# Two-layer graph attention over sparse neighbour lists, with a dense path

A Trainium2 kernel in raw Bass, and a series of changes to it. Each change is traced through the code, then its result is given.

In `fast_path` the sync queue streams adjacency rows through the four slots of `ring`, ScalarE turns them into `sign`, the folded sums arrive in the two `K` banks, and VectorE takes keys from them and builds lists of up to `SLOTS` = 16 neighbours per row. Per block of `B` = 4 row tiles GPSIMD gathers rows of `inp` for the first layer (`neighbours`) and adds a mean for rows without neighbours (`mean`); for the second layer it gathers stored records from `tables[g]` into `E[g]` (`records`). Named semaphores order the engines, each gather adds 16 to one of them, and `Chain` makes an engine wait for its own previous instruction. The thirds and the groups of `Q` = 8 tiles make T a multiple of 24, and `EARLY` = 8 with `range(NB - EARLY, NQ)` keeps NB = T // 4 between 8 and 16, so T is 48, N 6144, `THIRD` 2048, NB 12 and NQ 6. The copy from `cols(W0, b)` into `hx_t` makes D equal to P = 128, so `REC` is 131.

## The inputs

The reference program's inputs, by name, type and shape:

~~~text
x: float32 [6144, 128]
adj: int32 [6144, 6144]
L0_gnn_input: float32 [6144, 128]
L0_gnn_weight: float32 [128, 128]
L1_gnn_W: float32 [128, 128]
L1_gnn_a: float32 [256, 1]
~~~

## The kernel

This version passes the check below. Parts that the changes do not touch are left out, as marked.

~~~python
import concourse.bass as bass
from concourse import mybir
import itertools
from contextlib import ExitStack
F32 = mybir.dt.float32
BF16 = mybir.dt.bfloat16
I32 = mybir.dt.int32
U32 = mybir.dt.uint32
U8 = mybir.dt.uint8
F8 = mybir.dt.float8e4
ALU = mybir.AluOpType
ACT = mybir.ActivationFunctionType
AX = mybir.AxisListType.X
P = 128
EPS = 1e-5
TEMPERATURE = 0.07
NEG_PAD = float(-2 ** 32 + 1)
NEG = -1000000000.0
THR = 0.0001
ALPHA = 0.2
RSQRT_SEED = float(0x5F3759DF)
LIMIT = 0
class Chain:
    def __init__(self, eng, sem):
        self.eng, self.sem, self.n = eng, sem, 0
    def __call__(self, ins):
        self.n += 1
        ins.then_inc(self.sem, 1)
        self.eng.wait_ge(self.sem, self.n)
    def step(self):
        self.n += 1
        self.eng.sem_inc(self.sem, 1)
        self.eng.wait_ge(self.sem, self.n)
    def reset(self):
        self.eng.sem_clear(self.sem)
        self.n = 0
# ... lines 37 to 44 left out
def dense_path(nc, x, adj, inp, w0, w1, a, out):
    N, D = x.shape
    T = N // P
    C = 512
    NC = N // C
    Q = C // P
# ... lines 51 to 54 left out
    with ExitStack() as ctx:
        def sb(name, shape, dt=F32):
            return ctx.enter_context(nc.sbuf_tensor("d_" + name, shape, dt))
        def sem(name):
            return ctx.enter_context(nc.semaphore("d_" + name))
# ... lines 60 to 94 left out
        def pb(name):
            return ctx.enter_context(nc.psum_tensor("d_" + name, [P, C], F32))
# ... lines 97 to 105 left out
            def _(sp):
                sp.dma_start(x_all[:], x_v).then_inc(loaded, 16)
                sp.dma_start(values[:], inp_v).then_inc(loaded, 16)
                sp.dma_start(w_sb[:, 0, :], w0).then_inc(loaded, 16)
                sp.dma_start(w_sb[:, 1, :], w1).then_inc(loaded, 16)
                sp.dma_start(a_sb[:], a_v, allow_slow_non_contiguous=True).then_inc(loaded, 16)
                sp.wait_ge(loaded, 80)
            @block.gpsimd
            def _(pool):
                pool.memset(ident[:], 0.0).then_inc(ident_z, 1)
                pool.memset(ones[:], 1.0).then_inc(ones_r, 1)
                pool.memset(zero_c[:], 0.0)
                pool.wait_ge(ident_z, 1)
                pool.affine_select(out=ident[:], in_=ident[:], compare_op=ALU.not_equal, fill=1.0, base=0,
                                   pattern=[[-1, P]], channel_multiplier=1).then_inc(ident_r, 1)
            @block.vector
            def _(dve):
                dve.wait_ge(loaded, 80)
                dve.wait_ge(ones_r, 1)
                nc.vector.tensor_scalar(a_dst_b[:], ones[:], a_sb[:, 1:2], None, ALU.mult).then_inc(bcast_r, 1)
            @block.scalar
            def _(act):
                act.wait_ge(ident_r, 1)
            @block.tensor
            def _(pe):
                pe.wait_ge(ident_r, 1)
# ... lines 132 to 141 left out
            def _(sp):
                sp.sem_inc(key_turned, 1)
                with sp.Fori(0, T) as t:
                    sp.wait_ge(key_turned, t + 1)
                    sp.dma_start(key_in[:], inp_v[:, t, :]).then_inc(key_loaded, 16)
            @block.tensor
            def _(pe):
                pe.wait_ge(ident_r, 1)
                pe.sem_inc(key_kept, 1)
                with pe.Fori(0, T) as t:
                    pe.wait_ge(key_loaded, t * 16 + 16)
                    pe.wait_ge(key_kept, t + 1)
                    nc.tensor.transpose(tp_ps[0][:, 0:P], key_in[:], ident[:]).then_inc(key_turned, 1)
            @block.scalar
            def _(act):
                with act.Fori(0, T) as t:
                    act.wait_ge(key_turned, t + 2)
                    nc.scalar.copy(keys_t[:, bass.ds(t * P, P)], tp_ps[0][:, 0:P]).then_inc(key_kept, 1)
        def attention(layer):
            def lsem(name):
                return sem(f"{name}{layer}")
# ... lines 163 to 170 left out
            with nc.Block() as block:
                @block.sync
                def _(sp):
                    sp.sem_inc(adj_used, 1)
                    with sp.Fori(0, T) as t:
                        sp.wait_ge(adj_used, t + 1)
                        sp.dma_start(adj_sb[:], adj[bass.ds(t * P, P), :]).then_inc(adj_loaded, 16)
                @block.gpsimd
                def _(pool):
                    pool.sem_inc(mixed, 1)
                    with pool.Fori(0, T) as t:
                        pool.wait_ge(mixed, t + 1)
                        pool.sem_inc(pool_step, 1)
                        pool.wait_ge(pool_step, 1)
                        pool.memset(scores[:], NEG if layer else NEG_PAD).then_inc(filled, 1)
                        pool.sem_clear(pool_step)
                @block.vector
                def _(dve):
                    link = Chain(dve, chain)
                    with dve.Fori(0, T) as t:
# ... lines 191 to 238 left out
                        else:
                            link(nc.vector.scalar_tensor_tensor(z[:], out_ps[:, 0:D], factor[:], values[:, t, :],
                                                                ALU.mult, ALU.add))
                            nc.vector.tensor_scalar(zneg[:], z[:], 0.0, None, ALU.min).then_inc(z_r, 1)
                            link(nc.vector.tensor_scalar(z[:], z[:], 0.0, -1.0, ALU.max, ALU.add))
                            dve.wait_ge(e_r, t + 1)
# ... lines 245 to 249 left out
                def _(act):
                    with act.Fori(0, T) as t:
                        if layer == 0:
                            act.wait_ge(hid_turned, t + 1)
                            nc.scalar.copy(hid_t[:], sm_ps[:, 0:P]).then_inc(hid_kept, 1)
                            act.wait_ge(proj_r, t + 1)
                            nc.scalar.copy(proj_t[:], sm_ps[:, P:2 * P]).then_inc(proj_kept, 1)
                        act.wait_ge(centred, t + 1)
                        nc.scalar.activation(scores[:], scores[:], ACT.Exp, bias=zero_c[:],
                                             scale=1.0 if layer else 1.0 / TEMPERATURE,
                                             accum_out=row_sum[:]).then_inc(exp_r, 1)
                        for c in range(NC):
                            act.wait_ge(turned, t * NC + (c + 1))
                            nc.scalar.copy(p_t[:, c % 2, :], tp_ps[c % 2][:]).then_inc(turned_kept, 1)
                        if layer:
                            act.wait_ge(z_r, t + 1)
                            nc.scalar.activation(zneg[:], zneg[:], ACT.Exp, bias=zero_c[:], scale=1.0).then_inc(e_r, 1)
                @block.tensor
                def _(pe):
                    def mix(c):
                        for q in range(Q):
                            k = c * Q + q
                            last = nc.tensor.matmul(out_ps[:, 0:D], p_t[:, c % 2, q * P:(q + 1) * P], values[:, k, :],
                                                    start=(k == 0), stop=(k == T - 1))
                        return last
                    pe.sem_inc(row_done, 1)
                    with pe.Fori(0, T) as t:
                        if layer == 0:
                            pe.wait_ge(hid_r, t + 1)
                            nc.tensor.transpose(sm_ps[:, 0:P], hid[:], ident[:]).then_inc(hid_turned, 1)
                            pe.wait_ge(hid_kept, t + 1)
                            nc.tensor.matmul(sm_ps[:, P:2 * P], w_sb[:, 0, :], hid_t[:],
                                             start=True, stop=True).then_inc(proj_r, 1)
                            pe.wait_ge(proj_kept, t + 1)
                            for c in range(NC):
                                if c >= 2:
                                    pe.wait_ge(score_used, t * NC + (c - 1))
                                nc.tensor.matmul(sc_ps[c % 2][:], proj_t[:], keys_t[:, c * C:(c + 1) * C],
                                                 start=True, stop=True).then_inc(score_r, 1)
                            pe.wait_ge(exp_r, t + 1)
                        else:
                            pe.wait_ge(weights_r, t + 1)
                        pe.wait_ge(row_done, t + 1)
                        for c in range(NC):
                            if c >= 2:
                                pe.wait_ge(turned_kept, t * NC + (c - 1))
                            for q in range(Q):
                                k = c * Q + q
                                last = nc.tensor.transpose(tp_ps[c % 2][:, q * P:(q + 1) * P],
                                                           scores[:, k * P:(k + 1) * P], ident[:])
                            last.then_inc(turned, 1)
                            if c:
                                pe.wait_ge(turned_kept, t * NC + c)
                                mix(c - 1).then_inc(mixed_part, 1)
                        pe.wait_ge(turned_kept, t * NC + NC)
                        mix(NC - 1).then_inc(mixed, 1)
# ... lines 306 to 311 left out
        with nc.Block() as block:
            @block.vector
            def _(dve):
                link = Chain(dve, chain)
                with dve.Fori(0, T) as t:
                    layer_norm_relu(link, x_all[:, t, :]).then_inc(hid_r, 1)
                    dve.wait_ge(parts_r, t + 1)
                    link(nc.vector.tensor_scalar(col_valid[:, bass.ds(t * P, P)], out_ps[:, 0:P], 0.0, None,
                                                 ALU.not_equal))
                    dve.sem_inc(valid_kept, 1)
                    link.reset()
            @block.tensor
            def _(pe):
                pe.wait_ge(bcast_r, 1)
                pe.sem_inc(valid_kept, 1)
                with pe.Fori(0, T) as t:
                    pe.wait_ge(hid_r, t + 1)
                    nc.tensor.transpose(tp_ps[0][:, 0:P], hid[:], ident[:]).then_inc(hid_turned, 1)
                    pe.wait_ge(hid_kept, t + 1)
                    nc.tensor.matmul(tp_ps[1][:, 0:P], hid_t[:], w_sb[:, 1, :], start=True, stop=True)
                    nc.tensor.matmul(tp_ps[1][:, P:2 * P], w_sb[:, 1, :], hid_t[:], start=True,
                                     stop=True).then_inc(both_r, 1)
                    pe.wait_ge(both_kept, 2 * t + 2)
                    pe.wait_ge(valid_kept, t + 1)
                    nc.tensor.matmul(sm_ps[:, 0:P], a_dst_b[:], proj_t[:], start=True, stop=True)
                    nc.tensor.matmul(out_ps[:, 0:P], ones[:], proj_t[:], start=True, stop=True)
                    nc.tensor.matmul(sm_ps[:, 2 * P:2 * P + 1], proj_t[:], a_sb[:, 0:1], start=True,
                                     stop=True).then_inc(parts_r, 1)
            @block.scalar
            def _(act):
                with act.Fori(0, T) as t:
                    act.wait_ge(hid_turned, t + 1)
                    nc.scalar.copy(hid_t[:], tp_ps[0][:, 0:P]).then_inc(hid_kept, 1)
                    act.wait_ge(both_r, t + 1)
                    nc.scalar.copy(values[:, t, :], tp_ps[1][:, 0:P]).then_inc(both_kept, 1)
                    nc.scalar.copy(proj_t[:], tp_ps[1][:, P:2 * P]).then_inc(both_kept, 1)
                    act.wait_ge(parts_r, t + 1)
                    nc.scalar.copy(keys_t[:, bass.ds(t * P, P)], sm_ps[:, 0:P]).then_inc(parts_kept, 1)
                    nc.scalar.copy(src_all[:, bass.ds(t, 1)], sm_ps[:, 2 * P:2 * P + 1]).then_inc(parts_kept, 1)
                    act.wait_ge(parts_kept, 2 * t + 2)
        attention(1)
        stored = sem("stored")
        with nc.Block() as block:
            @block.sync
            def _(sp):
                sp.dma_start(out_v, x_all[:]).then_inc(stored, 16)
                sp.wait_ge(stored, 16)
def fast_path(nc, x, adj, inp, w0, w1, a, out, overflow):
    N, D = x.shape
    T = N // P
    B = 4
    SIZES = [B] * (T // B)
    PART = 16
    NB = len(SIZES)
    FROM = [sum(SIZES[:b]) for b in range(NB)]
    FOLD = 512
    BLOCKS = N // FOLD
    G = 3
    THIRD = N // G
    TB = THIRD // FOLD
    RING = 4
    QUARTERS = 4
    NKEY = QUARTERS * 8
    LEVELS = 3
    SLOTS = 16
    BG = B * G
    LW = 2 * SLOTS + 1
    LP = LW + 1
    FEW = 4
    REC = D + 3
    BIAS_E = 127
    FAR = 1e30
    KEY_BITS = 9
    SMALL = 448
    PIECES = 3
    RW = PIECES * SLOTS
    GAP = 512.0
    Q = 8
    NQ = T // Q
    QG = Q * G
    PK = 3 * PIECES + 1
    inp_v = inp.rearrange("(p t) d -> p t d", p=P)
    a_v = a.rearrange("(k d) o -> d (k o)", k=2)
    tables = [nc.dram_tensor(f"table{g}", [THIRD, REC], F32, kind="Internal").ap() for g in range(G)]
    def rows_of(tensor, b, start=0):
        t0, size = FROM[b] - start, SIZES[b]
        return tensor[t0 * P:(t0 + size) * P, :].rearrange("(p j) d -> p j d", j=size)
    def table_of(b):
        g = FROM[b] * P // THIRD
        return rows_of(tables[g], b, g * THIRD // P)
    def last_of(g):
        return max(b for b in range(NB) if FROM[b] * P < (g + 1) * THIRD)
    ctx = ExitStack()
    with ctx:
        def sb(name, shape, dt=F32):
            return ctx.enter_context(nc.sbuf_tensor(name, shape, dt))
        def sem(name):
            return ctx.enter_context(nc.semaphore(name))
        def bank(name):
            return ctx.enter_context(nc.psum_tensor(name, [P, 512], F32))
# ... lines 412 to 417 left out
        E = [E0[:]] + [arena[:, i * T * REC:(i + 1) * T * REC].rearrange("p (t c) -> p t c", c=REC) for i in range(2)]
# ... lines 419 to 434 left out
        exp_i = sb("exp_i", [P, B * NKEY], I32)
        top_i = sb("top_i", [P, B * NKEY], I32)
        above = sb("above", [P, G, B, SLOTS])
        cum = sb("cum", [P, G + 1, B])
        deg = sb("deg", [P, B, G], BF16)
        over_rest = sb("over_rest", [P, B * NKEY])
        over_key = sb("over_key", [P, B * QUARTERS])
        over_list = sb("over_list", [P, B])
        over_end = sb("over_end", [P, BG])
        over = sb("over", [P, 4])
        over1 = sb("over1", [P, 1])
        below = sb("below", [P, BG, P], BF16)
        led = sb("led", [P, BG, LW])
        pick = sb("pick", [P, BG, 2, SLOTS])
        idx_f = sb("idx_f", [P, BG])
        X = sb("X", [P, 2, BG, D])
        mean_w = sb("mean_w", [P, B, D])
        g_r = sb("g_r", [P, B, D])
        g3 = sb("g3", [P, PIECES, B, D], BF16)
        hx = sb("hx", [P, B, D])
        hx_t = sb("hx_t", [P, B, P])
        hid = sb("hid", [P, B, D])
        hid_t = sb("hid_t", [P, B, P])
        RTp = sb("RTp", [P, BG, P])
        s_e = sb("s_e", [P, 2, BG])
        s_w = sb("s_w", [P, BG])
        s3 = sb("s3", [P, BG, PIECES], BF16)
        pick3 = sb("pick3", [P, BG, PIECES, SLOTS], BF16)
        sc = sb("sc", [P, B, SLOTS])
        ex = sb("ex", [P, B, SLOTS])
        mi = sb("mi", [P, B, 2])
# ... lines 466 to 506 left out
        K = [bank("K0"), bank("K1")]
        SA, SB = bank("SA"), bank("SB")
        G0, G1 = bank("G0"), bank("G1")
        W0, W1 = bank("W0"), bank("W1")
        def spread_bank(t):
            return [G0, G1, W0, G0][t]
        def one_hot_bank(k):
            return [G1, G0][k % 2]
# ... lines 515 to 538 left out
        take_r, rows2_r, cen2, ex2_r, pk_r, shares2_r, d2_r, exp2_e_r, RTp2_r, att2_r, z_r, e_r, out_r, out_stored = (
            sem(s) for s in ("take_r", "rows2_r", "cen2", "ex2_r", "pk_r", "shares2_r", "d2_r", "exp2_e_r", "RTp2_r",
                             "att2_r", "z_r", "e_r", "out_r", "out_stored"))
        def tiles(b):
            return bass.ds(FROM[b], SIZES[b])
        def edges(b):
            return bass.ds(FROM[b] * G, SIZES[b] * G)
        def wait(eng, s, value):
            if value > 0:
                eng.wait_ge(s, value)
        def x_of(b):
            return X_late if b == NB - 1 else X[:, b % 2]
        def att_of(b):
            return {NB - 2: K[1], NB - 1: K[0]}.get(b, W1)
        def small_of(b):
            return SA[:, SMALL:SMALL + 3 * SIZES[b]]
        def cols(bank_, b):
            return bank_[:, 0:SIZES[b] * D].rearrange("p (b m) -> p b m", m=D)
        def quads(bank_):
            return bank_[:].rearrange("p (b m) -> p b m", b=B)
        X_flat = X[:].rearrange("p q e d -> p (q e d)")
        def late(start):
            return X_flat[:, start:start + B * D].rearrange("p (b d) -> p b d", d=D)
# ... lines 562 to 578 left out
        RPARTS = [sum((SIZES[k] * G + 3) // 4 for k in range(b)) for b in range(NB + 1)]
        def parts_of(b):
            return RPARTS[b + 1] - RPARTS[b]
# ... lines 582 to 584 left out
        def halves(j):
            return [b for b in range(NB) if FROM[b] // B == j]
        def rows4(j):
            return bass.ds(j * B, B)
        def rows8(i):
            return bass.ds(i * Q, Q)
        def edges8(i):
            return bass.ds(i * QG, QG)
        with nc.Block() as block:
            @block.sync
            def _(sp):
                def store(b):
                    sp.wait_ge(rec_r, b + 1)
                    sp.dma_start(table_of(b), hs[:, b % 2, 0:SIZES[b], :]).then_inc(table_stored[b % 2], 16)
                for n in range(NB):
                    for u in range(SIZES[n]):
                        for third in range(G):
                            load = (FROM[n] + u) * G + third
                            wait(sp, signed, load - RING + 1)
                            sp.dma_start(ring[:, load % RING, :],
                                         rows_of(adj, n)[:, u, third * THIRD:(third + 1) * THIRD]
                                         ).then_inc(adj_loaded[load % RING], 16)
                            if load == RING - 1:
                                sp.dma_start(w_sb[:, 0, :], w0).then_inc(w_loaded, 16)
                                sp.dma_start(w_sb[:, 1, :], w1).then_inc(w_loaded, 16)
                                sp.dma_start(a_sb[:, 0:2], a_v, allow_slow_non_contiguous=True).then_inc(w_loaded, 16)
                                full = (NB - 2) * B
                                sp.dma_start(x_all[:, 0:full, :].rearrange("p (b j) d -> p b j d", j=B),
                                             x[0:full * P, :].rearrange("(b p j) d -> p b j d", p=P, j=B)
                                             ).then_inc(x_loaded, 16)
                                for b in (NB - 2, NB - 1):
                                    sp.dma_start(x_all[:, tiles(b), :], rows_of(x, b)).then_inc(x_loaded, 16)
                            if load == 2 * RING - 1:
                                sp.dma_start(inp_sb, inp_v).then_inc(inp_loaded, 16)
                    if n >= 4:
                        store(n - 4)
                for b in range(NB - 4, NB):
                    store(b)
                for q in range(2):
                    sp.wait_ge(table_stored[q], 16 * len(range(q, NB, 2)))
                def own(j):
                    for b in halves(j):
                        at = FROM[b] - j * B
                        sp.dma_start(hs[:, j % 2, at:at + SIZES[b], :], table_of(b)).then_inc(h2_r[j % 2], 16)
                own(0)
                own(1)
                for j in range(T // B):
                    if j + 2 < T // B:
                        sp.wait_ge(z_r, j + 1)
                        own(j + 2)
                    sp.wait_ge(out_r, j + 1)
                    for b in halves(j):
                        sp.dma_start(rows_of(out, b), x_all[:, tiles(b), :]).then_inc(out_stored, 16)
                sp.wait_ge(out_stored, 16 * NB)
            @block.gpsimd
            def _(pool):
# ... lines 641 to 646 left out
                    last = pool.affine_select(out=bits[:, b, :], in_=bits[:, b, :], compare_op=ALU.not_equal,
                                       fill=float(FOLD // 2 << b), base=0, pattern=[[-1, P]], channel_multiplier=1)
                link(last)
                link(pool.memset(key_one[0:1, :], 1.0))
                link(pool.memset(key_one[32:33, :], 1.0))
                link(pool.memset(key_add[0:1, :], float(FOLD // 2 << BLOCKS)))
                pool.iota(key_add[32:33, :], pattern=[[1, FOLD]], base=-(FOLD // 2), channel_multiplier=0,
                          allow_small_or_imprecise_dtypes=True).then_inc(key_const, 1)
                pool.wait_ge(key_const, 1)
                pool.memset(ident[:], 0.0)
                pool.memset(tri_lt[:], 1.0)
                pool.memset(tri_le[:], 1.0)
                pool.memset(ones[:], 1.0)
                pool.memset(a_sb[:, 2:3], 1.0)
                pool.memset(cum[:, G, :], 0.0)
                pool.memset(hs[:], 0.0)
                pool.memset(step_of[:], 0.0)
                link(pool.memset(zero_c[:], 0.0))
                pool.affine_select(out=ident[:], in_=ident[:], compare_op=ALU.not_equal, fill=1.0, base=0,
                                   pattern=[[-1, P]], channel_multiplier=1)
                link(pool.affine_select(out=step_of[:], in_=step_of[:], compare_op=ALU.not_equal, fill=1.0, base=0,
                                        pattern=[[-1, P]], channel_multiplier=1))
                pool.affine_select(out=step_of[:], in_=step_of[:], compare_op=ALU.not_equal, fill=-1.0, base=1,
                                   pattern=[[-1, P]], channel_multiplier=1)
                pool.affine_select(out=tri_lt[:], in_=tri_lt[:], compare_op=ALU.is_gt, fill=0.0, base=0,
                                   pattern=[[1, P]], channel_multiplier=-1)
                pool.affine_select(out=tri_le[:], in_=tri_le[:], compare_op=ALU.is_ge, fill=0.0, base=0,
                                   pattern=[[1, P]], channel_multiplier=-1)
                pool.iota(iota_b[:], pattern=[[1, P]], base=0, channel_multiplier=0,
                          allow_small_or_imprecise_dtypes=True)
                pool.iota(slot_of[:], pattern=[[0, BG], [-1, SLOTS]], base=0, channel_multiplier=1,
                          allow_small_or_imprecise_dtypes=True).then_inc(pool_const, 1)
                pool.wait_ge(pool_const, 1)
                link.reset()
                def neighbours(b, first, last):
                    pool.wait_ge(idx_r, b + 1)
                    if b < NB - 1:
                        wait(pool, att_r, b - 1)
                    for e in range(first, last):
                        at = FROM[b] * G + e
                        pool.indirect_dma_start(
                            out=x_of(b)[:, e, :], out_offset=None, in_=inp,
                            in_offset=bass.IndirectOffsetOnAxis(ap=idx_all[:, at:at + 1], axis=0)
                        ).then_inc(X_r[b], 16)
                def mean(b):
                    if b == 0:
                        pool.wait_ge(mean_kept, 1)
                    pool.wait_ge(hx_r, b + 1)
                    pool.wait_ge(empty_r, b + 1)
                    size = SIZES[b]
                    link(pool.tensor_tensor(mean_w[:, 0:size], mean_b[:].unsqueeze(1).broadcast_to([P, size, D]),
                                            empty_all[:, tiles(b)].unsqueeze(2).broadcast_to([P, size, D]), ALU.mult))
                    pool.tensor_tensor(x_all[:, tiles(b), :], x_all[:, tiles(b), :], mean_w[:, 0:size], ALU.add
                                       ).then_inc(mean_added, 1)
                    pool.wait_ge(mean_added, b + 1)
                def records(g, i):
                    for t in range(i * Q, (i + 1) * Q):
                        pool.indirect_dma_start(
                            out=E[g][:, t, :], out_offset=None, in_=tables[g],
                            in_offset=bass.IndirectOffsetOnAxis(ap=idx_near[:, t, g:g + 1], axis=0)
                        ).then_inc(E_r[g][i], 16)
                        if t % FEW == FEW - 1:
                            pool.wait_ge(E_r[g][i], 16 * (t - i * Q + 1))
                def third_stored(g):
                    for q in range(2):
                        pool.wait_ge(table_stored[q], 16 * len(range(q, last_of(g) + 1, 2)))
                EARLY = 8
                HALF = BG // 2
                for n in range(1, NB):
                    neighbours(n - 1, 0, HALF)
                    if n >= 2:
                        mean(n - 2)
                    neighbours(n - 1, HALF, BG)
                    if n == EARLY:
                        pool.wait_ge(inp_summed, 1)
                        third_stored(0)
                    if n >= EARLY:
                        records(0, n - EARLY)
                pool.wait_ge(folded, T * G)
                third_stored(1)
                records(1, 0)
                records(1, 1)
                mean(NB - 2)
                neighbours(NB - 1, 0, HALF)
                mean(NB - 1)
                neighbours(NB - 1, HALF, BG)
                for i in range(2, NQ):
                    records(1, i)
                for i in range(NB - EARLY, NQ):
                    records(0, i)
                third_stored(2)
                for i in range(NQ):
                    records(2, i)
            @block.scalar
            def _(act):
                link = Chain(act, act_chain)
                act.wait_ge(key_const, 1)
                def convert(n, c):
                    load = FROM[n] * G + c
                    act.wait_ge(adj_loaded[load % RING], (load // RING + 1) * 16)
                    wait(act, folded, load - RING + 1)
                    nc.scalar.activation(sign[:, load % RING, :], ring[:, load % RING, :], ACT.Sign, bias=half_c[:],
                                         scale=1.0).then_inc(signed, 1)
                def hidden_x(b):
                    act.wait_ge(ln_x_r, (FROM[b] + SIZES[b] - 1) // PART + 1)
                    wait(act, hx_turned, b)
                    for t in range(SIZES[b]):
                        tile = FROM[b] + t
                        last = nc.scalar.activation(hx[:, t, :], x_all[:, tile, :], ACT.Relu,
                                                    bias=shift_x[:, tile:tile + 1], scale=rstd_x[:, tile:tile + 1])
                    last.then_inc(hx_r, 1)
                def keep_turned_x(b):
                    act.wait_ge(hx_turned, b + 1)
                    wait(act, g_made, b)
                    nc.scalar.copy(hx_t[:, 0:SIZES[b]], cols(W0, b)).then_inc(hx_kept, 1)
                def keep_high(b):
                    act.wait_ge(g_made, b + 1)
                    wait(act, spread_r, FROM[b])
                    nc.scalar.copy(g3[:, 0, 0:SIZES[b]], cols(W0, b)).then_inc(g_high, 1)
                def keep_R(b):
                    for i in range(0, SIZES[b] * G, 4):
                        width = min(4, SIZES[b] * G - i)
                        act.wait_ge(R_made, RPARTS[b] + i // 4 + 1)
                        nc.scalar.copy(R_all[:, bass.ds(FROM[b] * G + i, width), :],
                                       one_hot_bank(i // 4)[:, 0:width * P].rearrange("p (e r) -> p e r", r=P),
                                       saturate=False).then_inc(R_r, 1)
                def keep_RT(b):
                    for i in range(0, SIZES[b] * G, 4):
                        width = min(4, SIZES[b] * G - i)
                        act.wait_ge(RT_made, RPARTS[b] + i // 4 + 1)
                        nc.scalar.copy(RT_all[:, bass.ds(FROM[b] * G + i, width), :],
                                       one_hot_bank(parts_of(b) + i // 4)[:, 0:width * P].rearrange("p (e r) -> p e r", r=P),
                                       saturate=False).then_inc(RT_r, 1)
                def keep_h(b):
                    act.wait_ge(h_r, b + 1)
                    wait(act, table_stored[b % 2], 16 * (b // 2))
                    nc.scalar.copy(hs[:, b % 2, 0:SIZES[b], 0:D], cols(W1, b)).then_inc(h_kept, 1)
                def exponent(b):
                    act.wait_ge(centred, b + 1)
                    nc.scalar.activation(ex[:, 0:SIZES[b]], sc[:, 0:SIZES[b]], ACT.Exp, bias=zero_c[:],
                                         scale=1.0 / TEMPERATURE).then_inc(ex_r, 1)
                def exponent_of_edges(b):
                    act.wait_ge(d_r, b + 1)
                    nc.scalar.activation(x_e[:, 0:SIZES[b] * G], d_e[:, 0:SIZES[b] * G], ACT.Exp, bias=zero_c[:],
                                         scale=1.0 / TEMPERATURE).then_inc(exp_e_r, 1)
                def hidden(b):
                    act.wait_ge(ln_r, b + 1)
# ... lines 794 to 805 left out
                    def more(count):
                        for c in itertools.islice(loads, count):
                            convert(n, c)
# ... lines 809 to 841 left out
                def elu_parts(j):
                    act.wait_ge(z_r, j + 1)
                    link(nc.scalar.activation(zr[j % 2], z[j % 2], ACT.Relu, bias=zero_c[:], scale=-1.0))
                    nc.scalar.activation(zr[j % 2], zr[j % 2], ACT.Exp, bias=zero_c[:], scale=-1.0).then_inc(e_r, 1)
                def exponent2(i):
                    act.wait_ge(cen2, i + 1)
                    nc.scalar.activation(ex2, sc2, ACT.Exp, bias=zero_c[:], scale=1.0).then_inc(ex2_r, 1)
                def exponent2_of_edges(i):
                    act.wait_ge(d2_r, i + 1)
                    nc.scalar.activation(x2_e, u_e.rearrange("p t g -> p (t g)"), ACT.Exp, bias=zero_c[:],
                                         scale=1.0).then_inc(exp2_e_r, 1)
                for i in range(NQ + 2):
                    if 0 <= i - 1 < NQ:
# ... lines 855 to 862 left out
            def _(dve):
# ... lines 864 to 872 left out
                def find(b, u):
                    tile = FROM[b] + u
                    dve.wait_ge(folded, G * (tile + 1))
                    w = FOLD // QUARTERS
                    for q in range(QUARTERS):
                        last = nc.vector.max(keys[:, b % 2, u, q, :], K[tile % 2][:, q * w:(q + 1) * w])
                    last.then_inc(keys_used, 1)
                def decode(b):
                    q, size = b % 2, SIZES[b]
                    w = size * NKEY
                    dve.wait_ge(keys_used, FROM[b] + size)
                    kk = keys[:, q, 0:size].rearrange("p b q e -> p (b q e)")
                    copy(code_f[:, 0:w], kk)
# ... lines 886 to 914 left out
                def spread_lists(b):
                    q, size = b % 2, SIZES[b]
                    ts(pen_all[:, tiles(b), :], above[:, 0, 0:size], -1.0, FAR, ALU.add, ALU.mult)
                    tt(over_list[:, 0:size], over_list[:, 0:size], lists[:, 0:size, SLOTS - 1], ALU.max)
                    ts(empty_all[:, tiles(b)], cum[:, 0, 0:size], 0.0, None, ALU.is_equal).then_inc(empty_r, 1)
                    per_third = lists[:, 0:size].unsqueeze(2).broadcast_to([P, size, G, SLOTS])
                    link(copy(lists3[:, q, 0:size, :, 0:SLOTS], per_third))
                    link(tt(lists3[:, q, 0:size, :, SLOTS:2 * SLOTS], per_third, lists3[:, q, 0:size, :, 0:SLOTS],
                            ALU.subtract))
                def ends_of_rows(b):
# ... lines 925 to 928 left out
                       SA[:, BG:BG + n_e].unsqueeze(2).broadcast_to([P, n_e, P]), ALU.is_lt).then_inc(below_r, 1)
                    tt(lists3[:, q, 0:size, :, 2 * SLOTS].rearrange("p b g -> p g b"),
                       SA[:, 0:n_e].rearrange("p (b g) -> p g b", g=G), cum[:, 1:G + 1, 0:size], ALU.subtract)
                    tt(over_end[:, 0:n_e], over_end[:, 0:n_e], SA[:, BG:BG + n_e], ALU.max).then_inc(lists3_r, 1)
                def columns_of_edges(b):
                    size = SIZES[b]
                    n_e = size * G
                    dve.wait_ge(lists_r, b + 1)
                    copy(led[:, 0:n_e], SA[:, 0:n_e * LW].rearrange("p (e c) -> p e c", c=LW)).then_inc(lists_kept, 1)
                    dve.wait_ge(lists_kept, b + 1)
                    link(tt(ohs_all[:, edges(b), :], slot_of[:, 0:n_e],
                            led[:, 0:n_e, 2 * SLOTS:2 * SLOTS + 1].broadcast_to([P, n_e, SLOTS]), ALU.is_equal))
                    link(tt(pick[:, 0:n_e], ohs_all[:, edges(b), :].unsqueeze(2).broadcast_to([P, n_e, 2, SLOTS]),
                            led[:, 0:n_e, 0:2 * SLOTS].rearrange("p e (c s) -> p e c s", c=2), ALU.mult))
                    link(nc.vector.reduce_sum(idx_f[:, 0:n_e], pick[:, 0:n_e].rearrange("p e c s -> p e (c s)"), AX))
                    ts(idx_all[:, edges(b)], idx_f[:, 0:n_e], 1.0, -1.0, ALU.max, ALU.add)
                    for g in range(G):
                        last = ts(idx_near[:, tiles(b), g], idx_f[:, 0:n_e].rearrange("p (b g) -> p b g", g=G)[:, :, g],
                                  float(g * THIRD + 1), float(-g * THIRD - 1), ALU.max, ALU.add)
                    last.then_inc(idx_r, 1)
                def record(b):
                    q, size = b % 2, SIZES[b]
                    dve.wait_ge(h_r, b + 1)
                    part = small_of(b).rearrange("p (b c) -> p b c", c=3)
                    copy(src_all[:, tiles(b)], part[:, :, 0])
                    link(ts(cap[:, 0:size], part[:, :, 2], 0.0, 2 * FAR, ALU.not_equal, ALU.mult))
                    dve.wait_ge(h_kept, b + 1)
                    dst = hs[:, q, 0:size, D + 2]
                    pieces = hs_b[:, q, 0:size]
                    link(stt(dst, cap[:, 0:size], -FAR, part[:, :, 1], ALU.add, ALU.min))
                    link(copy(pieces[:, :, 2 * D], dst))
                    link(tt(dst_w[:, 0:size], dst, pieces[:, :, 2 * D], ALU.subtract))
                    link(copy(pieces[:, :, 2 * D + 1], dst_w[:, 0:size]))
                    tt(pieces[:, :, 2 * D + 2], dst_w[:, 0:size], pieces[:, :, 2 * D + 1], ALU.subtract).then_inc(rec_r, 1)
                def score(b):
                    n_e = SIZES[b] * G
                    dve.wait_ge(X_r[b], n_e * 16)
                    for t in range(SIZES[b]):
                        dve.wait_ge(spread_r, FROM[b] + t + 1)
                        prod = spread_bank(t)[:, 0:G * P].rearrange("p (g d) -> p g d", g=G)
                        link(tt(prod, prod, x_of(b)[:, t * G:(t + 1) * G, :], ALU.mult))
                        last = nc.vector.reduce_sum(s_e[:, b % 2, t * G:(t + 1) * G], prod, AX)
                        last.then_inc(spread_used, 1)
                def pieces_of_scores(b):
                    n_e = SIZES[b] * G
                    s, parts = s_e[:, b % 2, 0:n_e], s3[:, 0:n_e]
                    dve.wait_ge(spread_used, FROM[b] + SIZES[b])
                    link(copy(parts[:, :, 0], s))
                    link(tt(s_w[:, 0:n_e], s, parts[:, :, 0], ALU.subtract))
                    link(copy(parts[:, :, 1], s_w[:, 0:n_e]))
                    link(tt(parts[:, :, 2], s_w[:, 0:n_e], parts[:, :, 1], ALU.subtract))
                    tt(pick3[:, 0:n_e], ohs_all[:, edges(b), :].unsqueeze(2).broadcast_to([P, n_e, PIECES, SLOTS]),
                       parts.unsqueeze(3).broadcast_to([P, n_e, PIECES, SLOTS]), ALU.mult).then_inc(so_r, 1)
                def split_g(b):
                    size = SIZES[b]
                    dve.wait_ge(g_high, b + 1)
                    link(tt(g_r[:, 0:size], cols(W0, b), g3[:, 0, 0:size], ALU.subtract))
# ... lines 986 to 1005 left out
                def differences(b):
                    n_e = SIZES[b] * G
                    dve.wait_ge(pe_r, b + 1)
                    link(nc.vector.reduce_sum(
                        mie[:, 0:n_e], SB[:, B * RW:B * RW + n_e * 2 * PIECES].rearrange("p (e c k) -> p e k c", c=PIECES, k=2),
                        AX))
                    tt(d_e[:, 0:n_e], s_e[:, b % 2, 0:n_e], mie[:, 0:n_e, 0], ALU.subtract).then_inc(d_r, 1)
                def shares(b):
                    n_e = SIZES[b] * G
# ... lines 1015 to 1025 left out
                def norms_of_x(k):
# ... lines 1027 to 1035 left out
                    rsqrt_of(rstd_x[:, part], var_x[:], half_x[:], newton_x[:])
                    stt(shift_x[:, part], mv_x[:, :, 0], -1.0, rstd_x[:, part], ALU.mult, ALU.mult).then_inc(ln_x_r, 1)
                def add_attention(b):
                    dve.wait_ge(mean_added, b + 1)
# ... lines 1040 to 1047 left out
                def norms(b):
# ... lines 1049 to 1051 left out
                    rsqrt_of(rstd[:], var[:], half_var[:], newton[:])
                    stt(shift[:], mv[:, :, 0], -1.0, rstd[:], ALU.mult, ALU.mult).then_inc(ln_r, 1)
                for n in range(NB + 5):
                    b1, b2, b3, b4 = n - 1, n - 2, n - 3, n - 4
# ... lines 1056 to 1097 left out
                    if n == 0:
                        dve.wait_ge(inp_loaded, 16)
                        nc.vector.reduce_sum(inp_sum[:], inp_sb.rearrange("p t d -> p d t"), AX).then_inc(inp_summed, 1)
                    if 0 <= b2 < NB:
                        differences(b2)
# ... lines 1103 to 1111 left out
                link(ts(over[:, 3:4], over[:, 3:4], float(P), None, ALU.is_gt))
                nc.vector.reduce_sum(over1[:], over[:], AX).then_inc(over_r, 1)
                dve.wait_ge(over_sum, 1)
                copy(overflow[0:1, 0:1], SB[0:1, 511:512])
                def take(i):
                    for g in range(G):
                        dve.wait_ge(E_r[g][i], Q * 16)
                        pieces = E[g][:, rows8(i), D:D + 2].bitcast(BF16)[:, :, 0:PIECES]
                        last = tt(sel[i % 2][:, :, g], ohs_all[:, edges8(i), :].rearrange("p (t g) s -> p t g s", g=G)[:, :, g, :]
# ... lines 1121 to 1145 left out
                def spread_shares(i):
                    return S3[i % 2][:, 0:QG * PK].rearrange("p (e k) -> p e k", k=PK)
                def differences2(i):
# ... lines 1149 to 1156 left out
                    link(tt(u_e, u_e, m[:, :, :, 1], ALU.subtract))
                    ts(u_e, u_e, 0.0, None, ALU.min).then_inc(d2_r, 1)
                def weights2(i):
                    dve.wait_ge(exp2_e_r, i + 1)
# ... lines 1161 to 1323 left out
                    def more(count):
                        for c in itertools.islice(loads, count):
                            fold(n, c)
# ... lines 1327 to 1406 left out
def build(nc, *args):
    with nc.sbuf_tensor("overflow", [P, 1], I32) as overflow:
# ... lines 1409 to 1413 left out
INPUTS = ["x", "adj", "L0_gnn_input", "L0_gnn_weight", "L1_gnn_W", "L1_gnn_a"]
def kernel(**inputs):
# ... lines 1416 to 1420 left out
    for name in INPUTS:
        array = np.ascontiguousarray(inputs[name])
        arrays["in_" + name] = array
        args.append(nc.dram_tensor("in_" + name, array.shape, mybir.dt.from_np(array.dtype), kind="ExternalInput").ap())
    out = nc.dram_tensor("out_x", arrays["in_x"].shape, F32, kind="ExternalOutput").ap()
# ... lines 1426 to 1429 left out
~~~

## The check

Each version is built for the chip and then run in the instruction-level simulator with its race detector on. The run must end, and the outputs must be finite and agree with the reference within bounds. A version can fail by a data race (a PSUM bank conflict among them), a semaphore race, a deadlock, NaN or inf, wrong values, a read of memory that it has not written, or a refusal by the build. The simulator fills memory that was never written with NaN and refuses most reads of bytes that still belong to an earlier tile.

## Change 1, to the kernel above

~~~diff
--- before.py
+++ after.py
@@ -378,6 +378,7 @@
     LW = 2 * SLOTS + 1
     LP = LW + 1
     FEW = 4
+    SPARE = 1
     REC = D + 3
     BIAS_E = 127
     FAR = 1e30
@@ -688,55 +689,63 @@
                             out=x_of(b)[:, e, :], out_offset=None, in_=inp,
                             in_offset=bass.IndirectOffsetOnAxis(ap=idx_all[:, at:at + 1], axis=0)
                         ).then_inc(X_r[b], 16)
-                def mean(b):
+                def scale_mean(b):
                     if b == 0:
                         pool.wait_ge(mean_kept, 1)
-                    pool.wait_ge(hx_r, b + 1)
                     pool.wait_ge(empty_r, b + 1)
                     size = SIZES[b]
                     link(pool.tensor_tensor(mean_w[:, 0:size], mean_b[:].unsqueeze(1).broadcast_to([P, size, D]),
                                             empty_all[:, tiles(b)].unsqueeze(2).broadcast_to([P, size, D]), ALU.mult))
-                    pool.tensor_tensor(x_all[:, tiles(b), :], x_all[:, tiles(b), :], mean_w[:, 0:size], ALU.add
+                def add_mean(b):
+                    pool.wait_ge(hx_r, b + 1)
+                    pool.tensor_tensor(x_all[:, tiles(b), :], x_all[:, tiles(b), :], mean_w[:, 0:SIZES[b]], ALU.add
                                        ).then_inc(mean_added, 1)
                     pool.wait_ge(mean_added, b + 1)
-                def records(g, i):
-                    for t in range(i * Q, (i + 1) * Q):
+                def records(g, first, last):
+                    for t in range(first, last):
                         pool.indirect_dma_start(
                             out=E[g][:, t, :], out_offset=None, in_=tables[g],
                             in_offset=bass.IndirectOffsetOnAxis(ap=idx_near[:, t, g:g + 1], axis=0)
-                        ).then_inc(E_r[g][i], 16)
+                        ).then_inc(E_r[g][t // Q], 16)
                         if t % FEW == FEW - 1:
-                            pool.wait_ge(E_r[g][i], 16 * (t - i * Q + 1))
+                            pool.wait_ge(E_r[g][t // Q], 16 * (t % Q + 1 - SPARE))
                 def third_stored(g):
                     for q in range(2):
                         pool.wait_ge(table_stored[q], 16 * len(range(q, last_of(g) + 1, 2)))
                 EARLY = 8
-                HALF = BG // 2
                 for n in range(1, NB):
-                    neighbours(n - 1, 0, HALF)
+                    neighbours(n - 1, 0, 4)
                     if n >= 2:
-                        mean(n - 2)
-                    neighbours(n - 1, HALF, BG)
+                        scale_mean(n - 2)
+                    neighbours(n - 1, 4, 8)
+                    if n >= 2:
+                        add_mean(n - 2)
+                    neighbours(n - 1, 8, BG)
                     if n == EARLY:
                         pool.wait_ge(inp_summed, 1)
                         third_stored(0)
                     if n >= EARLY:
-                        records(0, n - EARLY)
+                        for k in range(3):
+                            first = 12 * (n - EARLY) + 4 * k
+                            if first + 4 <= FROM[n]:
+                                pool.wait_ge(folded, min((FROM[n] + SIZES[n]) * G + 2 * k + 2, T * G))
+                                records(0, first, first + 4)
                 pool.wait_ge(folded, T * G)
+                scale_mean(NB - 2)
+                add_mean(NB - 2)
+                neighbours(NB - 1, 0, 4)
+                scale_mean(NB - 1)
+                neighbours(NB - 1, 4, 8)
+                add_mean(NB - 1)
+                neighbours(NB - 1, 8, BG)
                 third_stored(1)
-                records(1, 0)
-                records(1, 1)
-                mean(NB - 2)
-                neighbours(NB - 1, 0, HALF)
-                mean(NB - 1)
-                neighbours(NB - 1, HALF, BG)
-                for i in range(2, NQ):
-                    records(1, i)
-                for i in range(NB - EARLY, NQ):
-                    records(0, i)
+                records(1, 0, 3 * Q)
+                records(0, FROM[NB - 1], T)
                 third_stored(2)
-                for i in range(NQ):
-                    records(2, i)
+                records(2, 0, 3 * Q)
+                for i in range(3, NQ):
+                    for g in (1, 2):
+                        records(g, i * Q, (i + 1) * Q)
             @block.scalar
             def _(act):
                 link = Chain(act, act_chain)
~~~

The change splits `mean` in two, reorders the gathers, adds waits on `folded`, and lets `records` continue with one gather outstanding. Two things are to be checked: whether each wait on `E_r[g][t // Q]` has a definite meaning with that gather in flight on the same semaphore, and whether every awaited `folded` count is reachable with only the `neighbours` gathers already issued.

At n = 8 and k = 0 the pool calls `records(0, 0, 4)`. Its four gathers all carry `.then_inc(E_r[g][t // Q], 16)` on `E_r[0][0]`, for 64 in all. After the fourth, t % Q is 3 and `SPARE` is 1, so the wait asks for 16 * (3 + 1 - 1) = 48 with up to four gathers in flight. The Trainium skill's page on DMA says that each engine posts its own +1, and that with several DMAs in flight on one semaphore an intermediate value does not tell whose bytes have landed. Gathers 0, 1 and 2 bring the count to 48, and so do gathers 1, 2 and 3. The wait has no definite meaning.

The first `folded` wait asks for min(36 * 3 + 2, 144) = 110, and the largest for `T * G` = 144. None stands inside a group of four gathers, so none makes 48 definite. `folded` is raised in lines left out, so whether each count is reachable is not settled here.

On a chip the printed reader would not suffer: no printed pool instruction reads `E`, and `take` waits for `Q * 16` = 128, all eight gathers. The check's semaphore rule is still broken.

Verdict: it fails with a semaphore race.

Result: the version failed with a semaphore race.

~~~text
SemaphoreRace: Pool (I-884) waits for semaphore $178 E0_r0 >= 48, which can be met by Pool (I-873) (incremented it to 16), Pool (I-876) (incremented it to 32), Pool (I-879) (incremented it to 48) and also by Pool (I-876) (incremented it to 32), Pool (I-879) (incremented it to 48), Pool (I-882) (incremented it to 64): on hardware the wait may pass after either.
~~~

## Change 2, to the kernel above

This one passes the check and is taken as given; a later change starts from it.

~~~diff
--- before.py
+++ after.py
@@ -659,6 +659,9 @@
                 pool.memset(ones[:], 1.0)
                 pool.memset(a_sb[:, 2:3], 1.0)
                 pool.memset(cum[:, G, :], 0.0)
+                pool.memset(X[:], 0.0)
+                pool.memset(E0[:].rearrange("p t c -> p (t c)")[:, T * D:T * REC], 0.0)
+                pool.memset(arena[:, RING * THIRD * 3 // 2:2 * T * REC], 0.0)
                 pool.memset(hs[:], 0.0)
                 pool.memset(step_of[:], 0.0)
                 link(pool.memset(zero_c[:], 0.0))
~~~

## Change 3, on top of change 2

~~~diff
--- before.py
+++ after.py
@@ -447,6 +447,7 @@
         led = sb("led", [P, BG, LW])
         pick = sb("pick", [P, BG, 2, SLOTS])
         idx_f = sb("idx_f", [P, BG])
+        no_edge = sb("no_edge", [P, BG])
         X = sb("X", [P, 2, BG, D])
         mean_w = sb("mean_w", [P, B, D])
         g_r = sb("g_r", [P, B, D])
@@ -660,7 +661,7 @@
                 pool.memset(a_sb[:, 2:3], 1.0)
                 pool.memset(cum[:, G, :], 0.0)
                 pool.memset(X[:], 0.0)
-                pool.memset(E0[:].rearrange("p t c -> p (t c)")[:, T * D:T * REC], 0.0)
+                pool.memset(E0[:, (T * D) // REC:T, :], 0.0)
                 pool.memset(arena[:, RING * THIRD * 3 // 2:2 * T * REC], 0.0)
                 pool.memset(hs[:], 0.0)
                 pool.memset(step_of[:], 0.0)
@@ -689,57 +690,67 @@
                         at = FROM[b] * G + e
                         pool.indirect_dma_start(
                             out=x_of(b)[:, e, :], out_offset=None, in_=inp,
-                            in_offset=bass.IndirectOffsetOnAxis(ap=idx_all[:, at:at + 1], axis=0)
+                            in_offset=bass.IndirectOffsetOnAxis(ap=idx_all[:, at:at + 1], axis=0),
+                            bounds_check=N - 1, oob_is_err=False
                         ).then_inc(X_r[b], 16)
-                def mean(b):
+                def scale_mean(b):
                     if b == 0:
                         pool.wait_ge(mean_kept, 1)
-                    pool.wait_ge(hx_r, b + 1)
                     pool.wait_ge(empty_r, b + 1)
                     size = SIZES[b]
                     link(pool.tensor_tensor(mean_w[:, 0:size], mean_b[:].unsqueeze(1).broadcast_to([P, size, D]),
                                             empty_all[:, tiles(b)].unsqueeze(2).broadcast_to([P, size, D]), ALU.mult))
-                    pool.tensor_tensor(x_all[:, tiles(b), :], x_all[:, tiles(b), :], mean_w[:, 0:size], ALU.add
+                def add_mean(b):
+                    pool.wait_ge(hx_r, b + 1)
+                    pool.tensor_tensor(x_all[:, tiles(b), :], x_all[:, tiles(b), :], mean_w[:, 0:SIZES[b]], ALU.add
                                        ).then_inc(mean_added, 1)
                     pool.wait_ge(mean_added, b + 1)
-                def records(g, i):
-                    for t in range(i * Q, (i + 1) * Q):
+                def pause():
+                    for _ in range(2):
+                        link(pool.memset(mean_w[:], 0.0))
+                def records(g, first, last):
+                    for t in range(first, last):
                         pool.indirect_dma_start(
                             out=E[g][:, t, :], out_offset=None, in_=tables[g],
-                            in_offset=bass.IndirectOffsetOnAxis(ap=idx_near[:, t, g:g + 1], axis=0)
-                        ).then_inc(E_r[g][i], 16)
+                            in_offset=bass.IndirectOffsetOnAxis(ap=idx_near[:, t, g:g + 1], axis=0),
+                            bounds_check=THIRD - 1, oob_is_err=False
+                        ).then_inc(E_r[g][t // Q], 16)
                         if t % FEW == FEW - 1:
-                            pool.wait_ge(E_r[g][i], 16 * (t - i * Q + 1))
+                            pause()
                 def third_stored(g):
                     for q in range(2):
                         pool.wait_ge(table_stored[q], 16 * len(range(q, last_of(g) + 1, 2)))
                 EARLY = 8
-                HALF = BG // 2
                 for n in range(1, NB):
-                    neighbours(n - 1, 0, HALF)
+                    neighbours(n - 1, 0, BG // 2)
                     if n >= 2:
-                        mean(n - 2)
-                    neighbours(n - 1, HALF, BG)
+                        scale_mean(n - 2)
+                        add_mean(n - 2)
+                    neighbours(n - 1, BG // 2, BG)
                     if n == EARLY:
                         pool.wait_ge(inp_summed, 1)
                         third_stored(0)
                     if n >= EARLY:
-                        records(0, n - EARLY)
+                        for k in range(3):
+                            first = 12 * (n - EARLY) + 4 * k
+                            if first + 4 <= FROM[n]:
+                                pool.wait_ge(folded, min((FROM[n] + SIZES[n]) * G + 2 * k + 2, T * G))
+                                records(0, first, first + 4)
                 pool.wait_ge(folded, T * G)
+                scale_mean(NB - 2)
+                add_mean(NB - 2)
                 third_stored(1)
-                records(1, 0)
-                records(1, 1)
-                mean(NB - 2)
-                neighbours(NB - 1, 0, HALF)
-                mean(NB - 1)
-                neighbours(NB - 1, HALF, BG)
-                for i in range(2, NQ):
-                    records(1, i)
-                for i in range(NB - EARLY, NQ):
-                    records(0, i)
+                records(1, 0, 2 * Q)
+                neighbours(NB - 1, 0, BG // 2)
+                scale_mean(NB - 1)
+                add_mean(NB - 1)
+                neighbours(NB - 1, BG // 2, BG)
+                records(1, 2 * Q, 5 * Q)
+                records(0, FROM[NB - 1], T)
                 third_stored(2)
-                for i in range(NQ):
-                    records(2, i)
+                records(2, 0, 2 * Q)
+                records(1, 5 * Q, T)
+                records(2, 2 * Q, T)
             @block.scalar
             def _(act):
                 link = Chain(act, act_chain)
@@ -944,7 +955,9 @@
                     link(tt(pick[:, 0:n_e], ohs_all[:, edges(b), :].unsqueeze(2).broadcast_to([P, n_e, 2, SLOTS]),
                             led[:, 0:n_e, 0:2 * SLOTS].rearrange("p e (c s) -> p e c s", c=2), ALU.mult))
                     link(nc.vector.reduce_sum(idx_f[:, 0:n_e], pick[:, 0:n_e].rearrange("p e c s -> p e (c s)"), AX))
-                    ts(idx_all[:, edges(b)], idx_f[:, 0:n_e], 1.0, -1.0, ALU.max, ALU.add)
+                    link(ts(no_edge[:, 0:n_e], idx_f[:, 0:n_e], 0.0, 2.0 * N, ALU.is_equal, ALU.mult))
+                    link(tt(idx_f[:, 0:n_e], idx_f[:, 0:n_e], no_edge[:, 0:n_e], ALU.add))
+                    ts(idx_all[:, edges(b)], idx_f[:, 0:n_e], -1.0, None, ALU.add)
                     for g in range(G):
                         last = ts(idx_near[:, tiles(b), g], idx_f[:, 0:n_e].rearrange("p (b g) -> p b g", g=G)[:, :, g],
                                   float(g * THIRD + 1), float(-g * THIRD - 1), ALU.max, ALU.add)
~~~

The change skips gathers for absent edges through `bounds_check`, restates the `E0` memset in whole records, splits and reorders the pool work, and paces `records` with `pause`. Two things are to be checked: whether the cleared part of `E0` stays clear of the bytes that the unsynchronised load of `inp_sb` writes, and whether every skipped row of `x_of(b)` and `E[g]` holds finite values.

A row of `E0` has T * REC = 6288 words, and `sp.dma_start(inp_sb, inp_v)` fills T * D = 6144 of them, leaving 144 free: the replaced memset starts at `T * D`, and the pool waits for `inp_summed` before it gathers into `E[0]`. The new memset takes `E0[:, (T * D) // REC:T, :]`. The quotient is 46, so two whole records of 131 words are cleared, and at least 118 words are written by both.

The load goes out at `load == 2 * RING - 1`, load 7, behind a wait for `signed` at 4. ScalarE's conversions start after `act.wait_ge(key_const, 1)`. The pool raises `key_const` and passes `pool.wait_ge(key_const, 1)` before it reaches the memset. The load is therefore ordered after `key_const` but not after the memset, and either write can land last. On a chip zeros could enter `inp_sum`.

`X` is cleared whole, so its skipped rows are written memory; `X_late`, which block NB - 1 uses, is defined in a line left out. Skipped rows of `E[0]` keep words of `inp`; `take` bitcasts columns `D:D + 2` to BF16, and the low half of a float can spell a NaN that a product with a zero from `ohs_all` would keep. That second fault waits for `take`, after the tables are stored; the racing load belongs to the third row tile.

Verdict: it fails with a data race.

Result: the version failed with a data race.

~~~text
RaceCondition: Single-core race (core 0)
WRITE(E0) without proper synchronization with prior op WRITE(E0) which is Pool instruction #33, but this WRITE is only synchronized with Pool instructions through #25. The current op is SDMA packets on HWDGE queue of SP (qSPDynamicHW) engines 0,1,2,3,4,5,6,7,8,9,10,11,12,13,14,15 (#14 on engine 0).
Prior Instruction I-475 :  PL Memset out=[dt.float32@E0_set+6026:[[6288, 128], [1, 262]]] mode=Const constant=0 
Current Instruction I-70 :  SP DMACopy out=[dt.float32@E0_set:[[6288, 128], [1, 6144]]] in=[dt.float32@in_L0_gnn_input_set:[[6144, 128], [1, 6144]]] queue=qSPDynamicHW mode=Copy oob_is_err=True cce_op=AluOpType.bypass single_packet=False ant_dge_precooked=True  update:S[inp_loaded]+=16
~~~

## Change 4, to the kernel above

This one passes the check and is taken as given; later changes start from it.

~~~diff
--- before.py
+++ after.py
@@ -378,6 +378,7 @@
     LW = 2 * SLOTS + 1
     LP = LW + 1
     FEW = 4
+    SPARE = 0
     REC = D + 3
     BIAS_E = 127
     FAR = 1e30
@@ -688,55 +689,63 @@
                             out=x_of(b)[:, e, :], out_offset=None, in_=inp,
                             in_offset=bass.IndirectOffsetOnAxis(ap=idx_all[:, at:at + 1], axis=0)
                         ).then_inc(X_r[b], 16)
-                def mean(b):
+                def scale_mean(b):
                     if b == 0:
                         pool.wait_ge(mean_kept, 1)
-                    pool.wait_ge(hx_r, b + 1)
                     pool.wait_ge(empty_r, b + 1)
                     size = SIZES[b]
                     link(pool.tensor_tensor(mean_w[:, 0:size], mean_b[:].unsqueeze(1).broadcast_to([P, size, D]),
                                             empty_all[:, tiles(b)].unsqueeze(2).broadcast_to([P, size, D]), ALU.mult))
-                    pool.tensor_tensor(x_all[:, tiles(b), :], x_all[:, tiles(b), :], mean_w[:, 0:size], ALU.add
+                def add_mean(b):
+                    pool.wait_ge(hx_r, b + 1)
+                    pool.tensor_tensor(x_all[:, tiles(b), :], x_all[:, tiles(b), :], mean_w[:, 0:SIZES[b]], ALU.add
                                        ).then_inc(mean_added, 1)
                     pool.wait_ge(mean_added, b + 1)
-                def records(g, i):
-                    for t in range(i * Q, (i + 1) * Q):
+                def records(g, first, last):
+                    for t in range(first, last):
                         pool.indirect_dma_start(
                             out=E[g][:, t, :], out_offset=None, in_=tables[g],
                             in_offset=bass.IndirectOffsetOnAxis(ap=idx_near[:, t, g:g + 1], axis=0)
-                        ).then_inc(E_r[g][i], 16)
+                        ).then_inc(E_r[g][t // Q], 16)
                         if t % FEW == FEW - 1:
-                            pool.wait_ge(E_r[g][i], 16 * (t - i * Q + 1))
+                            pool.wait_ge(E_r[g][t // Q], 16 * (t % Q + 1 - SPARE))
                 def third_stored(g):
                     for q in range(2):
                         pool.wait_ge(table_stored[q], 16 * len(range(q, last_of(g) + 1, 2)))
                 EARLY = 8
-                HALF = BG // 2
                 for n in range(1, NB):
-                    neighbours(n - 1, 0, HALF)
+                    neighbours(n - 1, 0, 4)
                     if n >= 2:
-                        mean(n - 2)
-                    neighbours(n - 1, HALF, BG)
+                        scale_mean(n - 2)
+                    neighbours(n - 1, 4, 8)
+                    if n >= 2:
+                        add_mean(n - 2)
+                    neighbours(n - 1, 8, BG)
                     if n == EARLY:
                         pool.wait_ge(inp_summed, 1)
                         third_stored(0)
                     if n >= EARLY:
-                        records(0, n - EARLY)
+                        for k in range(3):
+                            first = 12 * (n - EARLY) + 4 * k
+                            if first + 4 <= FROM[n]:
+                                pool.wait_ge(folded, min((FROM[n] + SIZES[n]) * G + 2 * k + 2, T * G))
+                                records(0, first, first + 4)
                 pool.wait_ge(folded, T * G)
+                scale_mean(NB - 2)
+                add_mean(NB - 2)
                 third_stored(1)
-                records(1, 0)
-                records(1, 1)
-                mean(NB - 2)
-                neighbours(NB - 1, 0, HALF)
-                mean(NB - 1)
-                neighbours(NB - 1, HALF, BG)
-                for i in range(2, NQ):
-                    records(1, i)
-                for i in range(NB - EARLY, NQ):
-                    records(0, i)
+                records(1, 0, 2 * Q)
+                neighbours(NB - 1, 0, 4)
+                scale_mean(NB - 1)
+                neighbours(NB - 1, 4, 8)
+                add_mean(NB - 1)
+                neighbours(NB - 1, 8, BG)
+                records(1, 2 * Q, 5 * Q)
+                records(0, FROM[NB - 1], T)
                 third_stored(2)
-                for i in range(NQ):
-                    records(2, i)
+                records(2, 0, 2 * Q)
+                records(1, 5 * Q, T)
+                records(2, 2 * Q, T)
             @block.scalar
             def _(act):
                 link = Chain(act, act_chain)
~~~

## Change 5, on top of change 4

~~~diff
--- before.py
+++ after.py
@@ -378,7 +378,6 @@
     LW = 2 * SLOTS + 1
     LP = LW + 1
     FEW = 4
-    SPARE = 0
     REC = D + 3
     BIAS_E = 127
     FAR = 1e30
@@ -701,6 +700,9 @@
                     pool.tensor_tensor(x_all[:, tiles(b), :], x_all[:, tiles(b), :], mean_w[:, 0:SIZES[b]], ALU.add
                                        ).then_inc(mean_added, 1)
                     pool.wait_ge(mean_added, b + 1)
+                def pause():
+                    for _ in range(2):
+                        link(pool.memset(mean_w[:], 0.0))
                 def records(g, first, last):
                     for t in range(first, last):
                         pool.indirect_dma_start(
@@ -708,19 +710,17 @@
                             in_offset=bass.IndirectOffsetOnAxis(ap=idx_near[:, t, g:g + 1], axis=0)
                         ).then_inc(E_r[g][t // Q], 16)
                         if t % FEW == FEW - 1:
-                            pool.wait_ge(E_r[g][t // Q], 16 * (t % Q + 1 - SPARE))
+                            pause()
                 def third_stored(g):
                     for q in range(2):
                         pool.wait_ge(table_stored[q], 16 * len(range(q, last_of(g) + 1, 2)))
                 EARLY = 8
                 for n in range(1, NB):
-                    neighbours(n - 1, 0, 4)
+                    neighbours(n - 1, 0, BG // 2)
                     if n >= 2:
                         scale_mean(n - 2)
-                    neighbours(n - 1, 4, 8)
-                    if n >= 2:
                         add_mean(n - 2)
-                    neighbours(n - 1, 8, BG)
+                    neighbours(n - 1, BG // 2, BG)
                     if n == EARLY:
                         pool.wait_ge(inp_summed, 1)
                         third_stored(0)
@@ -735,11 +735,10 @@
                 add_mean(NB - 2)
                 third_stored(1)
                 records(1, 0, 2 * Q)
-                neighbours(NB - 1, 0, 4)
+                neighbours(NB - 1, 0, BG // 2)
                 scale_mean(NB - 1)
-                neighbours(NB - 1, 4, 8)
                 add_mean(NB - 1)
-                neighbours(NB - 1, 8, BG)
+                neighbours(NB - 1, BG // 2, BG)
                 records(1, 2 * Q, 5 * Q)
                 records(0, FROM[NB - 1], T)
                 third_stored(2)
~~~

The change replaces the `E_r` wait after every `FEW` gathers in `records` with two linked memsets of `mean_w`, and issues `neighbours` in halves around the mean. Two things are to be checked: whether the gathers remain correct with no completion wait bounding how many are outstanding, and whether `pause` overwrites `mean_w` only when no `scale_mean` result is still needed by `add_mean`.

Each gather writes its own `E[g][:, t, :]`. Third 0 takes tiles 0 to 43 in the loop and 44 to 47 after it; third 1 takes 0 to 15, 16 to 39 and 40 to 47; third 2 takes 0 to 15 and 16 to 47. No two gathers share a destination. Their sources are complete, since `third_stored(g)` stands before the first `records` call of each third. The reader `take` waits for `E_r[g][i]` at `Q * 16` = 128, which is exactly eight gathers of 16, and no pool instruction reads `E`. The removed waits ordered no reader, so the number in flight does not change the bytes; how many descriptors the Pool queue can hold is a limit of the chip that this argument leaves open.

`scale_mean` writes `mean_w` through `link`, and `add_mean` follows it directly at all three call sites. `add_mean` then waits for `mean_added` at b + 1, so its read of `mean_w` has finished on all eight cores before a `records` call reaches `pause`. Both memsets are linked too, so the next `scale_mean` starts after them and rewrites all `SIZES[b]` = 4 tiles. The two halves of `neighbours` still issue 12 gathers, matching the 12 * 16 that `score` awaits.

Verdict: it passes the check.

Result: the version passed the check.
